# A change to a kernel

A Trainium2 kernel in raw Bass for eight cores. Each change is traced through the code before it is run; then its result is given, and at the end why.

## The inputs

From the reference program:

~~~python
kernel_name = 'mk_vit_tower_postln_d1_tok_img1024_r4_9bffa8'
~~~

The reference program's inputs, by name, type and shape, before any split over the cores:

~~~text
x: float32 [32, 3, 256, 256]
L0_tok_scharr: float32 [2, 1, 3, 3]
L0_attn_qkv_w: float32 [768, 256]
L0_attn_qkv_b: float32 [768]
L0_attn_proj_w: float32 [256, 256]
L0_attn_proj_b: float32 [256]
L0_ffn_router_weight: float32 [16, 256]
L0_ffn_e_bias: float32 [16]
L0_ffn_gate_w: float32 [16, 128, 256]
L0_ffn_up_w: float32 [16, 128, 256]
L0_ffn_down_w: float32 [16, 256, 128]
L0_ffn_sh_gate_w: float32 [256, 256]
L0_ffn_sh_up_w: float32 [256, 256]
L0_ffn_sh_down_w: float32 [256, 256]
~~~

## The kernel

This version passes the check below. Parts that the changes do not touch are left out, as marked.

~~~python
import concourse.bass as bass
from concourse import mybir
from contextlib import ExitStack
F32 = mybir.dt.float32
F32R = mybir.dt.float32r
BF16 = mybir.dt.bfloat16
ALU = mybir.AluOpType
ACT = mybir.ActivationFunctionType
AXX = mybir.AxisListType.X
AXY = mybir.AxisListType.XY
RMAX = bass.bass_isa.ReduceOp.max
P = 128
B = 32
# ... lines 14 to 16 left out
T = B * N
H, D = 16, 16
G, J = 4, 4
E, I = 16, 128
# ... lines 21 to 24 left out
OWN = B // NCORES
# ... lines 26 to 35 left out
DIRECT = [*range(OWN), B - 2, B - 1]
LATER = [n for n in range(B) if n not in DIRECT]
BATCHES = [LATER[8 * b:8 * b + 8] for b in range(4)]
# ... lines 39 to 54 left out
def quant_scalars(dve, link, mx, nmn, scale, inv, tmp, rest, done=None):
# ... lines 56 to 58 left out
    link(nc.vector.reciprocal(inv, scale))
# ... lines 60 to 63 left out
    link(nc.vector.reciprocal(rest, rest))
# ... lines 65 to 70 left out
def build(nc, x, scharr, qkv_w, qkv_b, qkv_b_col, proj_w, proj_b_col, router_t, e_bias, gate_t, up_t, down_t, out):
    hs = nc.dram_tensor("edges_scratch", (P, KC, OWN * N), F32).ap()
    qkv_s = nc.dram_tensor("qkv_scratch", (B, P, 6, N), F32).ap()
    ws = nc.dram_tensor("expert_weights_scratch", (OCH, E, CH), F32).ap()
    with ExitStack() as whole:
# ... lines 76 to 85 left out
        omx = keep("attn_max", [P, 2 * len(DIRECT) + len(BATCHES)])
        omn = keep("attn_min", [P, 2 * len(DIRECT) + len(BATCHES)])
# ... lines 88 to 99 left out
        rden_of, most_of, least_of = (k_place[2].bitcast(F32)[:, 512 * (t + 1):512 * (t + 2)] for t in range(3))
# ... lines 101 to 113 left out
        with ExitStack() as ab:
# ... lines 115 to 117 left out
            cmax = sb("cmax", [P, KC, B])
# ... lines 119 to 122 left out
            with ExitStack() as st:
# ... lines 124 to 156 left out
                HALF = B // 2
                with nc.Block() as block:
# ... lines 159 to 187 left out
                    def _(pool):
# ... lines 189 to 201 left out
                        nc.gpsimd.affine_select(out=own[:, :, :], in_=own[:, :, :], compare_op=ALU.is_ge, fill=0.0, base=0,
                                                pattern=[[-D, 2], [-32, J]], channel_multiplier=1).then_inc(s_mask, 1)
                        pool.wait_ge(s_mask, 2)
                        nc.gpsimd.affine_select(out=own[:, :, :], in_=own[:, :, :], compare_op=ALU.is_ge, fill=0.0, base=D - 1,
                                                pattern=[[D, 2], [32, J]], channel_multiplier=-1).then_inc(s_mask, 1)
# ... lines 207 to 210 left out
                        for r in range(3):
                            nc.gpsimd.memset(V[r][:, :, :, D:D + 1], 1.0)
                            nc.gpsimd.memset(V[r][:, :, :, D + 1:32], 0.0)
# ... lines 214 to 230 left out
                    def _(act):
# ... lines 232 to 241 left out
                        def high(i, a):
                            act.wait_ge(s_gray[a], i + 1)
                            act.wait_ge(s_conv[2 * a + 1], i)
                            nc.scalar.copy(gh[a][:, :, :], gray[a][:, :, :]).then_inc(s_gh[a], 1)
                        act.wait_ge(s_zero, 1)
                        for a in range(2):
                            nc.scalar.copy(gray[a][:, :, 0:C + 2:C + 1], diag[:, 0:2, 0:2]).then_inc(s_border, 1)
# ... lines 249 to 256 left out
                        nc.scalar.copy(bh[:, :, :, :], band[:, :, :, :]).then_inc(s_bh, 1)
# ... lines 258 to 379 left out
            with ExitStack() as st:
# ... lines 381 to 403 left out
                w_parts = [(k, wT[:, k, :], slice(0, 4 * P)) for k in range(KC)]
                w_parts += [(k, wT[:, 2, 2 * P * k:2 * P * k + 2 * P], slice(4 * P, 6 * P)) for k in range(KC)]
                with nc.Block() as block:
# ... lines 407 to 449 left out
                    def _(act):
                        act.wait_ge(s_cs, 2)
                        for k, ps, cols in w_parts:
                            nc.scalar.activation(whi[:, k, cols], ps, ACT.Copy, scale=csc[:, k:k + 1]).then_inc(s_wh, 1)
# ... lines 454 to 482 left out
                    def _(dve):
# ... lines 484 to 487 left out
                        nc.vector.reciprocal(cinv[:, :], csc[:, :]).then_inc(s_cs, 1)
# ... lines 489 to 492 left out
                        for q, (k, ps, cols) in enumerate(w_parts):
                            dve.wait_ge(s_wh, q + 1)
                            nc.vector.scalar_tensor_tensor(wlo[:, k, cols], ps, csc[:, k:k + 1], whi[:, k, cols].bitcast(F32),
# ... lines 496 to 530 left out
                    @block.gpsimd
                    def _(pool):
                        def excess(n, q):
                            o = over[n % 2][:, q, :, :]
                            first, second = (qk[n % QB][:, :, 2 * q + u, :] for u in range(2))
                            if n > 0:
                                pool.wait_ge(s_mm, 4 * (n - 1) + 2 * q + (2 if n < NCH - 1 else 0))
                            pool.wait_ge(s_qk, 4 * n + 2 * q + 2)
                            nc.gpsimd.tensor_tensor(o, first, second, ALU.subtract).then_inc(s_dif, 1)
                            pool.wait_ge(s_dif, 2 * n + q + 1)
                            nc.gpsimd.tensor_scalar(o, o, BIG, 0.0, ALU.min, ALU.max).then_inc(s_over, 1)
                        pool.wait_ge(s_cs, 2)
                        nc.gpsimd.tensor_scalar(xa[:, 0, :], hT[:, 0, 0:CH], cinv[:, 0:1], MAGIC, ALU.mult, ALU.add).then_inc(s_xa, 2)
                        pool.wait_ge(s_xa, 2)
                        nc.gpsimd.tensor_scalar(xr[0][:, 0, :], xa[:, 0, :], 1.0, -MAGIC, ALU.mult, ALU.add).then_inc(s_xr, 1)
                        for n in range(NCH):
                            for q in range(2):
                                excess(n, q)
                    @block.sync
                    def _(sp):
                        for n in range(NCH):
                            a = n % 2
                            sp.wait_ge(s_qk, 4 * n + 4)
                            sp.dma_start(qkv_s[2 * n:2 * n + 2, :, 0:4, :].rearrange("i p m t -> p i m t"), qk[n % QB][:, :, :, :]).then_inc(s_qst[n % QB], 16)
                            sp.wait_ge(s_vt, 2 * n + 2)
                            sp.dma_start(qkv_s[2 * n:2 * n + 2, :, 4:6, :].rearrange("i p t c -> p i t c"),
                                         vt[a][:, :, :].rearrange("p (i t) c -> p i t c", i=2)).then_inc(s_vst[a], 16)
                            if n == 2:
                                sp.wait_ge(s_qst[0], 16)
                                sp.wait_ge(s_vst[0], 16)
                                load(sp, 0)
                                load(sp, 1)
        lows = (("gate", [P, KC, NE, I]), ("up", [P, KC, NE, I]), ("down", [P, NE, C]), ("router", [P, KC, E]))
        with ExitStack() as place:
            graw, uraw, draw, rraw = (place.enter_context(nc.sbuf_tensor(f"{n}_raw", shape, F32)) for n, shape in lows)
        glo, ulo, dlo, rlo = (keep(f"{n}_lo", shape, F32R) for n, shape in lows)
        ghi, uhi, dhi, rhi = (keep(f"{n}_hi", shape, F32R) for n, shape in lows)
        def flat(t):
            if len(t.shape) == 4:
                return t[:, :, :, :].rearrange("p a e i -> p (a e i)")
            return t[:, :, :].rearrange("p a b -> p (a b)")
        s_sl, s_whi, s_ws = sem("ffn_staged"), sem("split_hi"), sem("expert_weights_stored")
        PIECES = 4
        HP = KC * NE * I // PIECES
        pieces = [(rraw, rhi, rlo, router_t, slice(0, KC * E))]
        for q in range(PIECES):
            for raw_, hi, lo, dram in ((graw, ghi, glo, gate_t), (uraw, uhi, ulo, up_t), (draw, dhi, dlo, down_t)):
                pieces.append((raw_, hi, lo, dram, slice(q * HP, q * HP + HP)))
        LOAD_FROM, SPLIT_FROM = 2, 6
        with ExitStack() as at:
            def sb(name, shape, dt=F32):
                return at.enter_context(nc.sbuf_tensor(name, shape, dt))
            def ps(name, shape, dt=F32):
                return at.enter_context(nc.psum_tensor(name, shape, dt))
            exta = sb("qkv_ext_all", [P, 2, 3])
            qinv, qrest, qtmp = (sb(n, [P, 3]) for n in ("qkv_inv", "qkv_rest", "qkv_tmp"))
            esc = sb("exp_scale", [P, 1])
            Q = [sb(f"Q{r}", [P, G, N], BF16) for r in range(3)]
            qT = [sb(f"qT{r}", [P, G, N], BF16) for r in range(3)]
            nm = [sb(f"neg_max{a}", [P, 2, H]) for a in range(2)]
            other = sb("attn_other", [P, 2, C])
            pr_ = [sb(f"probs{a}", [P, J, 2, N]) for a in range(2)]
            ot = [sb(f"ot{a}", [P, 2, N]) for a in range(2)]
            rden = [sb(f"rden{a}", [P, 2 * 2 * J]) for a in range(2)]
            pS = [ps(f"pS{a}", [P, 2, N]) for a in range(2)]
            pST = [ps(f"pST{a}", [P, 2, 2, N]) for a in range(2)]
            pO = ps("pO", [P, 2, N])
            pM = ps("pM", [P, 512])
            zT = pM[:, :].bitcast(BF16).rearrange("p (g q) -> p g q", g=G)
            s_ext, s_all, s_inv, s_qsc = (sem(n) for n in ("ext_ready", "ext_reduced", "qkv_inverses", "qkv_scales"))
            s_extT, s_rows = sem("ext_T"), sem("ext_rows_ready")
            ext_row, ext_rows = ot[0][0:6, 0, 0:1], ot[0][0:6, 1, 0:P]
            s_kr, s_k0 = sem("first_k_rounded"), sem("first_K_written")
            s_rnd, s_ki, s_qq, s_vq = (sem(n) for n in ("qkv_rounded", "k_int", "q_int", "v_int"))
            LEAD = 16
            WARM = 2
            s_only = [sem(f"single_heads_placed{r}") for r in range(2)]
            s_batch = sem("batch_scaled")
            s_S, s_red, s_hi, s_m, s_z, s_qT = (sem(n) for n in ("S_done", "S_reduced", "max_high", "max_parts", "max_T", "qT_ready"))
            s_st, s_exp, s_pv, s_ot, s_r, s_nc, s_norm = (sem(n) for n in (
# ... lines 611 to 616 stand in the diff
                @block.sync
                def _(sp):
                    def room(n):
                        sp.wait_ge(s_qq, 2 * (n - 2) + 2)
                        if n == 2:
                            sp.wait_ge(s_k0, 2)
                        else:
                            sp.wait_ge(s_ki, 2 * (n - 2))
                        sp.wait_ge(s_vq, n - 1)
                    for a in range(3):
                        sp.wait_ge(s_qst[a], 16 * len(range(a, NCH, 3)))
                    for a in range(2):
                        sp.wait_ge(s_vst[a], 16 * (NCH // 2))
                    def place(n):
                        sp.wait_ge(s_qq, 2 * n + 2)
                        if n >= 2:
                            sp.wait_ge(s_S, 16 * (n - 1))
                        for j in Q_only:
                            sp.dma_start(Q_only[j][n % 2][32 * j:32 * j + 32, :, :], Q[n % 3][32 * j:32 * j + 32, :, :]).then_inc(s_only[n % 2], 16)
                    for n in range(B):
                        place(n)
                        if n + 2 < B:
                            room(n + 2)
                            load(sp, n + 2)
                        k = n - LOAD_FROM
                        if 0 <= k < len(pieces):
                            raw_, _, _, dram, cols = pieces[k]
                            sp.dma_start(flat(raw_)[:, cols], flat(dram)[:, cols]).then_inc(s_sl, 16)
                @block.gpsimd
                def _(pool):
                    pool.wait_ge(s_inv, 1)
                    def rounds(n, parts):
                        r = n % 2
                        pool.wait_ge(s_ld[r], 16 * (n // 2 + 1))
                        for t in parts:
                            nc.gpsimd.tensor_scalar(raw[r][:, 2 * t:2 * t + 2, :], raw[r][:, 2 * t:2 * t + 2, :],
                                                    qinv[:, t:t + 1], MAGIC, ALU.mult, ALU.add).then_inc(s_rnd, 1)
                    def q_ints(n):
                        if n >= 3:
                            pool.wait_ge(s_st, 8 * (n - 2))
                        for gm in range(2):
                            nc.gpsimd.tensor_scalar(Q[n % 3][:, gm::2, :], raw[n % 2][:, 0:2, :], own1[:, gm:gm + 1], ownm[:, gm:gm + 1],
                                                    ALU.mult, ALU.add).then_inc(s_qq, 1)
                    def k_ints(n):
                        if n >= 3:
                            pool.wait_ge(s_st, 8 * (n - 2))
                        for gm in range(2):
                            nc.gpsimd.tensor_scalar(K[n % 3][:, gm::2, :], raw[n % 2][:, 2:4, :], own1[:, gm:gm + 1], kone[:, gm:gm + 1],
                                                    ALU.mult, ALU.add).then_inc(s_ki, 1)
                    def v_ints(n):
                        if n >= 3:
                            pool.wait_ge(s_pv, 4 * (n - 2))
                        nc.gpsimd.tensor_scalar(V[n % 3][:, :, :, 0:D], raw[n % 2][:, 4:6, :].rearrange("p t (h d) -> p t h d", d=D),
                                                1.0, -MAGIC, ALU.mult, ALU.add).then_inc(s_vq, 1)
                    parts_at = Tm[:, :, :, :].rearrange("p q g c -> p (q g c)").rearrange("p (a x) -> p a x", x=2 * P)[:, :, D:D + 2 * (P - D)]
                    parts_at = parts_at.rearrange("p a (s x) -> p a s x", s=2)
                    def part_of(k, m):
                        return parts_at[:, m::2, :, k:k + 32 * (J - 1) + 1:32]
                    def max_parts(n, m):
                        maxima = nm[n % 2][:, :, 8 * m:8 * m + 8].rearrange("p q (s j) -> p q s j", s=2)
                        pool.wait_ge(s_red, 16 * n + 8 * m + 8)
                        if n > 0:
                            pool.wait_ge(s_z, 2 * (n - 1) + m + 1)
                        nc.gpsimd.tensor_scalar(part_of(0, m), maxima, 1.0, 0.0, ALU.mult, ALU.add).then_inc(s_hi, 1)
                        pool.wait_ge(s_hi, 2 * n + m + 1)
                        nc.gpsimd.tensor_tensor(part_of(1, m), maxima, part_of(0, m), ALU.subtract).then_inc(s_m, 1)
# ... lines 683 to 688 stand in the diff
                    pool.wait_ge(s_rnd, 1)
                    q_ints(0)
                    rounds(1, (1,))
                    pool.wait_ge(s_rnd, 2)
                    k_ints(1)
                    rounds(0, (2,))
                    pool.wait_ge(s_rnd, 3)
                    v_ints(0)
                    rounds(1, (0,))
                    max_parts(0, 0)
                    pool.wait_ge(s_rnd, 4)
                    q_ints(1)
                    rounds(1, (2,))
                    pool.wait_ge(s_rnd, 5)
                    v_ints(1)
                    rounds(2, range(3))
                    for n in range(B):
                        max_parts(n, 1)
                        if n + 2 < B:
                            pool.wait_ge(s_rnd, 3 * n + 8)
                            k_ints(n + 2)
                            q_ints(n + 2)
                            v_ints(n + 2)
                        if n + 3 < B:
                            rounds(n + 3, (0,))
                        if n + 1 < B:
                            max_parts(n + 1, 0)
                        if n + 3 < B:
                            rounds(n + 3, (1, 2))
                        for b in range(len(BATCHES)):
                            if n == BATCHES[b][-1] + 2:
                                scale_batch(b)
                        k = n - SPLIT_FROM
                        if 0 <= k < len(pieces):
                            raw_, hi, lo, _, cols = pieces[k]
                            pool.wait_ge(s_whi, k + 1)
                            nc.gpsimd.tensor_tensor(flat(lo)[:, cols], flat(raw_)[:, cols], flat(hi).bitcast(F32)[:, cols],
                                                    ALU.subtract)
                @block.tensor
                def _(pe):
                    def S_room(n, c):
                        if c == 0:
                            if n == 0:
                                pe.wait_ge(s_k0, 2)
                            else:
                                pe.wait_ge(s_ki, 2 * n)
                            pe.wait_ge(s_qq, 2 * n + 2)
                        if 16 * n + c >= 2:
                            pe.wait_ge(s_red, 16 * n + c - 1)
                    def S_half(n, c, qt):
                        r, g, j = n % 3, c // J, head_of(c)
                        rows = slice(32 * j, 32 * j + 32)
                        return nc.tensor.matmul(pS[c % 2][:, qt, :], Q[r][rows, g, qt * P:qt * P + P], K[r][rows, g, :],
                                                start=True, stop=True)
                    def busy(c):
                        keep_clock(nc, 1, pS[c % 2][:, :, 0:160], identb, pint[:, :, 0:160])
                    def S(n, c):
                        S_room(n, c)
                        if n < WARM:
                            busy(c)
                        S_half(n, c, 0)
                        S_half(n, c, 1).then_inc(s_S, 1)
                    def S_full(n, c):
                        S_room(n, c)
                        pe.wait_ge(s_only[n % 2], 32 * (n // 2 + 1))
                        if n < WARM:
                            busy(c)
                        for qt in range(2):
                            last = nc.tensor.matmul(pS[c % 2][:, qt, :], Q_only[head_of(c)][n % 2][:, c // J, qt * P:qt * P + P], K[n % 3][:, c // J, :],
                                                    start=True, stop=True)
                        last.then_inc(s_S, 1)
                    def Z(n, m):
# ... lines 761 to 766 stand in the diff
                            for qt in range(2):
                                last = nc.tensor.transpose(zT[:, g, qt * P:qt * P + P], Tm[:, qt, g, :], identb[:, :])
                        last.then_inc(s_z, 1)
                    def ST_room(n, g, h2):
                        if g % 2 == 0 and h2 == 0:
                            pe.wait_ge(s_qT, 2 * n + g // 2 + 1)
                        if 8 * n + 2 * g + h2 >= 2:
                            pe.wait_ge(s_exp, 8 * n + 2 * g + h2 - 1)
                    def ST_part(n, g, h2, kt, j):
                        r, rows = n % 3, slice(32 * (2 * h2 + j), 32 * (2 * h2 + j) + 32)
                        return nc.tensor.matmul(pST[h2][:, j, kt, :], K[r][rows, g, kt * P:kt * P + P], qT[r][rows, g, :],
                                                start=True, stop=True)
                    def ST(n, g, h2):
                        ST_room(n, g, h2)
                        for kt in range(2):
                            for j in range(2):
                                last = ST_part(n, g, h2, kt, j)
                        last.then_inc(s_st, 1)
                    def S_and_ST(ahead, c, n, g, h2):
                        S_room(ahead, c)
                        if n < WARM:
                            busy(c)
                        S_half(ahead, c, 0)
                        ST_room(n, g, h2)
                        for j in range(2):
                            ST_part(n, g, h2, 0, j)
                        S_half(ahead, c, 1).then_inc(s_S, 1)
                        for j in range(2):
                            last = ST_part(n, g, h2, 1, j)
                        last.then_inc(s_st, 1)
                    def PV(n, g, kt):
                        r = n % 3
                        if kt == 0:
                            if g == 0:
                                pe.wait_ge(s_vq, n + 1)
                            pe.wait_ge(s_exp, 8 * n + 2 * g + 2)
                            if g % 2 == 0:
                                pe.wait_ge(s_ot, 2 * n + g // 2)
                        for j in range(J):
                            last = nc.tensor.matmul(pO[32 * j:32 * j + 32, g % 2, :], V[r][:, kt, 8 * (g // 2) + 2 * j + g % 2, :],
                                                    pr_[g % 2][:, j, kt, :], start=(kt == 0), stop=(kt == 1))
                        if kt == 1:
                            last.then_inc(s_pv, 1)
                    def R(n, h):
                        pe.wait_ge(s_ot, 2 * n + h + 1)
                        pe.wait_ge(s_qT, min(2 * n + h + 3, 2 * B))
                        if n == B - 1:
                            pe.wait_ge(s_norm, 2 * n + h)
                        for qt in range(2):
                            for g in range(2):
                                c = (qt * 2 + g) * P
                                last = nc.tensor.transpose(pM[:, c:c + P], ot[h][:, g, qt * P:qt * P + P], ident[:, :])
                        last.then_inc(s_r, 1)
                    pe.wait_ge(s_ext, 2)
                    nc.tensor.transpose(pM[0:6, 0:P], ext[:, :, :].rearrange("p e t -> p (e t)"), ident[:, :]).then_inc(s_extT, 1)
                    keep_clock(nc, 2, pST[0][:, 0, :, :], identb, pint[:, :, :])
                    pe.wait_ge(s_rows, 2)
                    nc.tensor.transpose(pM[:, 0:6], ext_rows, ident[0:6, 0:6]).then_inc(s_all, 1)
                    keep_clock(nc, 18, pST[0][:, 0, :, :], identb, pint[:, :, :])
                    order = [0, 1, 2, 3, 4, 6, 5] + list(range(7, 16))
                    for c in range(LEAD):
                        if c >= 6 and HEADS[c] in Q_only:
                            S_full(0, c)
                            continue
                        S(0, c)
                        keep_clock(nc, 2 if c < 6 else 1, pST[c % 2][:, 0, :, 0:160], identb, pint[:, :, 0:160])
                        if c == 12:
                            Z(0, 0)
                    for n in range(B):
                        for slot in range(16):
                            ahead, c = n + (slot + LEAD) // 16, (slot + LEAD) % 16
                            k = order[slot]
                            if k % 2 == 0:
                                if ahead < B:
                                    S_and_ST(ahead, c, n, k // 4, k // 2 % 2)
                                else:
                                    ST(n, k // 4, k // 2 % 2)
                            elif ahead < B:
                                S_full(ahead, c)
                            if k % 2 == 1 and k > 3:
                                PV(n, k // 4 - 1, k // 2 % 2)
                            elif k % 2 == 1 and n > 0:
                                PV(n - 1, 3, k // 2)
                            elif k % 2 == 1:
                                keep_clock(nc, 2, pO[:, :, :], identb, pint[:, :, :])
                            if slot in (0, 8) and n > 0:
                                R(n - 1, slot // 8)
                            if slot == 4:
                                Z(n, 1)
                            if slot == 12 and n + 1 < B:
                                Z(n + 1, 0)
                            if slot == 14 and n == B - 1:
                                R(n, 0)
                    PV(B - 1, 3, 0)
                    PV(B - 1, 3, 1)
                    R(B - 1, 1)
# ... lines 863 to 870 stand in the diff
                            nc.scalar.activation(pr_[g % 2][:, 2 * h2:2 * h2 + 2, :, :], pST[h2][:, :, :, :], ACT.Exp,
                                                 scale=esc[:, 0:1]).then_inc(s_exp, 1)
                    def evac(n, h):
                        act.wait_ge(s_pv, 4 * n + 2 * h + 2)
                        if n > 0:
                            act.wait_ge(s_r, 2 * n + h - 1)
                        nc.scalar.copy(ot[h][:, :, :], pO[:, :, :]).then_inc(s_ot, 1)
                    act.wait_ge(s_kr, 1)
                    nc.scalar.activation(K[0][:, 1::2, :], raw[0][:, 2:4, :], ACT.Identity, bias=kone[:, 1:2],
# ... lines 880 to 890 stand in the diff
                            raw_, hi, _, _, cols = pieces[k]
                            act.wait_ge(s_sl, 16 * (k + 1))
                            nc.scalar.copy(flat(hi)[:, cols], flat(raw_)[:, cols]).then_inc(s_whi, 1)
                        exps(n, 3)
                    evac(B - 1, 1)
                @block.vector
                def _(dve):
                    link = linker(dve)
                    for e, parts_ in enumerate((mx, nmn)):
                        last = nc.vector.tensor_reduce(ext[:, e, :], parts_[:, :, :].rearrange("p (t u) n -> p t (u n)", u=2), AXX, ALU.max)
                        last.then_inc(s_ext, 1)
                    dve.wait_ge(s_extT, 1)
                    nc.vector.reduce_max(ext_row, pM[0:6, 0:P], AXX).then_inc(s_rows, 1)
                    dve.wait_ge(s_rows, 1)
                    nc.vector.tensor_copy(ext_rows, ext_row.broadcast_to([6, P])).then_inc(s_rows, 1)
                    dve.wait_ge(s_all, 1)
                    link(nc.vector.tensor_copy(exta[:, :, :].rearrange("p e t -> p (e t)"), pM[:, 0:6]))
                    quant_scalars(dve, link, exta[:, 0, :], exta[:, 1, :], qsc[:, :], qinv[:, :], qtmp[:, :], qrest[:, :], s_inv)
                    dve.wait_ge(s_inv, 1)
                    dve.wait_ge(s_ld[0], 16)
                    nc.vector.tensor_scalar(raw[0][:, 2:4, :], raw[0][:, 2:4, :], qinv[:, 1:2], MAGIC, ALU.mult, ALU.add).then_inc(s_kr, 1)
                    dve.wait_ge(s_kr, 1)
                    nc.vector.tensor_scalar(K[0][:, 0::2, :], raw[0][:, 2:4, :], own1[:, 0:1], kone[:, 0:1],
                                            ALU.mult, ALU.add).then_inc(s_k0, 1)
                    nc.vector.scalar_tensor_tensor(esc[:, :], qsc[:, 0:1], D ** -0.5, qsc[:, 1:2], ALU.mult, ALU.mult).then_inc(s_qsc, 1)
                    def reduce(n, c):
                        h = J * (c // J) + head_of(c)
                        dve.wait_ge(s_S, 16 * n + c + 1)
                        if n >= 2 and c % 8 == 0:
                            dve.wait_ge(s_m, 2 * (n - 2) + c // 8 + 1)
                        nc.vector.tensor_reduce(nm[n % 2][:, :, h], pS[c % 2][:, :, :], AXX, ALU.max, negate=True).then_inc(s_red, 1)
                    def addq(n, m):
                        gs = slice(2 * m, 2 * m + 2)
                        dve.wait_ge(s_z, 2 * n + m + 1)
                        if n >= 3:
# ... lines 926 to 938 stand in the diff
                        out_ = attn_of(n)[:, :, P * h:P * h + P].rearrange("p t (u d) -> p t u d", d=D)
                        nc.vector.tensor_tensor_reduce(out_, src[:, :, 0:D].rearrange("p (t u) d -> p t u d", t=2),
                                                       rden[h][:, :].rearrange("p (t u) -> p t u", t=2).unsqueeze(3).broadcast_to([P, 2, 8, D]),
                                                       1.0, -BIG, ALU.mult, ALU.max, omx[:, k:k + 1]).then_inc(s_norm, 1)
                    def minimum(n, h):
                        dve.wait_ge(s_norm, 2 * n + h + 1)
# ... lines 945 to 959 stand in the diff
                        if c == 13:
                            addq(0, 0)
                    for n in range(B):
                        for slot in range(16):
                            if n + 1 < B:
                                reduce(n + 1, slot)
# ... lines 966 to 973 stand in the diff
                                if slot in (2, 10):
                                    if n - 1 in DIRECT:
# ... lines 976 to 981 stand in the diff
                                for b in range(len(BATCHES)):
                                    if n == BATCHES[b][-1] + 3 or n == B - 1 == BATCHES[b][-1] + 2:
                                        extremes(b)
                            if slot == 13 and n + 1 < B:
                                addq(n + 1, 0)
                    for h in range(2):
                        denominators(B - 1, h)
                        norm(B - 1, h)
                        minimum(B - 1, h)
                    linked(link)
        with ExitStack() as ff:
            def sb(name, shape, dt=F32):
                return ff.enter_context(nc.sbuf_tensor(name, shape, dt))
            def ps(name, shape, dt=F32):
                return ff.enter_context(nc.psum_tensor(name, shape, dt))
            eb = sb("e_bias_all", [P, E])
            oext, oexta = sb("attn_ext", [P, 2]), sb("attn_ext_all", [P, 2])
            osc, oinv, orest, otmp = (sb(n, [P, 1]) for n in ("attn_scale", "attn_inv", "attn_rest", "attn_tmp"))
            psc = sb("proj_scale_all", [P, KC])
            spread = [sb(f"weight_of_expert{a}", [P, CH]) for a in range(2)]
            lower4 = sb("lower4", [P, 4, 4])
            v_place = [V[r][:, :, :, :].rearrange("p t h d -> p (t h d)") for r in range(3)]
            edges_own = k_place[0].bitcast(F32).rearrange("p (k t) -> p k t", k=KC)
            yo, x1T = (k_place[1].bitcast(F32)[:, a * NT * C:(a + 1) * NT * C] for a in range(2))
            yo, x1T = yo.rearrange("p (t c) -> p t c", t=NT), x1T.rearrange("p (k t) -> p k t", k=KC)
            sl, sc_ = ([k_place[2].bitcast(F32)[:, a * CH:(a + 1) * CH] for a in r] for r in ((0, 1), (2, 3)))
            xh = [sb(f"h1T_hi{a}", [P, KC, CH], F32R) for a in range(2)]
            xl = [sb(f"h1T_lo{a}", [P, KC, CH], F32R) for a in range(2)]
            h1 = [v_place[a].rearrange("p (t c) -> p t c", t=NT) for a in range(2)]
            ys = v_place[2].rearrange("p (t c) -> p t c", t=NT)
            raw_place = [raw[r][:, :, :].rearrange("p a n -> p (a n)") for r in range(2)]
            oqT = raw_place[0][:, NT * E * E:].bitcast(BF16).rearrange("p (k t) -> p k t", k=KC)
            prod = [raw_place[1][:, a * CH:(a + 1) * CH] for a in range(2)]
            cT = raw_place[1][0:E, 2 * CH:3 * CH]
            oq = Tm[:, :, :, :].rearrange("p q g c -> p (q g c)").rearrange("p (t c) -> p t c", t=NT)
            st6, mv, rs = sb("ln_stats", [P, NT, 6]), sb("ln_mv", [P, NT, 2]), sb("ln_rstd", [P, NT])
            st6b, mvb, rsb = sb("ln2_stats", [P, NT, 6]), sb("ln2_mv", [P, NT, 2]), sb("ln2_rstd", [P, NT])
            sg, scb = (sb(n, [P, NT, E]) for n in ("scores", "scores_biased"))
            msk, picked = sb("scores_masked", [P, NT, E + 4]), sb("scores_picked", [P, NT, E + 4])
            top8 = sb("top_scores", [P, NT, 8])
            pmx, pmn = sb("pair_max", [P, 16, 2]), sb("pair_min", [P, 16, 2])
            g1, g2, g3, gsum, grank, gsel = (sb(n, [P, NT * 4]) for n in ("g1", "g2", "g3", "gsum", "grank", "gsel"))
            cmp4, cmp4b = sb("cmp4", [P, NT, 4, 4]), sb("cmp4b", [P, NT, 4, 4])
            comb = sb("combine", [P, NT, E])
            wsum = sb("weight_sum", [P, NT])
            mhalf = sb("minus_half", [P, NT])
            ph = [sb(f"prod_hi{a}", [P, CH], F32R) for a in range(3)]
            pl = [sb(f"prod_lo{a}", [P, CH], F32R) for a in range(3)]
            pG = [ps(f"pG{a}", [P, CH]) for a in range(2)]
            pU = [ps(f"pU{a}", [P, CH]) for a in range(2)]
            pI = ps("pI", [P, CH])
            pA = [ps(f"pA{a}", [P, 2, C]) for a in range(2)]
            pX = ps("pX", [P, CH])
            pXb = pX[:, :].bitcast(BF16)
            ORDER = list(range(E, NE)) + list(range(E))
            SHARED = NE - E
            FIRST = 2
            def attn_T_at(n, k):
                return pG[k][:, :].bitcast(BF16)[:, 0:CH] if n == 0 else pXb[:, k * CH:k * CH + CH]
            def proj_at(n, k):
                return pU[k][:, :] if n == 0 else pX[:, :]
            def tokens_at(n, h):
                return pA[h][:, :, :] if n == 0 else pX[:, :].rearrange("p (t c) -> p t c", t=2)
            def channels_at(n, k):
                return pG[k][:, :] if n == 0 else pX[:, :]
            s_own, s_eb, s_base = sem("own_edges_loaded"), sem("e_bias_loaded"), sem("edges_with_bias")
            s_ext2, s_osc, s_psc, s_cst = (sem(n) for n in ("attn_ext_ready", "attn_scales", "proj_scales", "ffn_consts"))
            s_spread = [sem(f"weights_spread{a}") for a in range(2)]
            s_extT2, s_rows2, s_all2 = (sem(n) for n in ("attn_ext_T", "attn_ext_rows", "attn_ext_reduced"))
            ext_row2, ext_rows2 = yo[0:2, 0, 0:1], yo[0:2, 1, 0:P]
            (s_oy, s_oq, s_oT, s_oTs, s_pj, s_x1, s_xn, s_mv, s_rs, s_h1, s_hT, s_xh, s_xl) = (sem(n) for n in (
                "attn_rounded", "attn_int_ready", "attn_T_done", "attn_T_ready", "proj_done", "x1_ready",
                "x1_transposed", "ln_mv_ready", "ln_rstd_ready", "h1_ready", "h1_transposed", "h1T_high", "h1T_low"))
            s_oy0, s_oq0, s_oTs0 = sem("attn_rounded_first"), sem("attn_int_first"), sem("attn_T_first")
            (s_rt, s_sig, s_cb, s_cT, s_cTs, s_route) = (sem(n) for n in (
                "router_done", "scores_ready", "combine_ready", "combine_T_done", "combine_T_ready", "route_chain"))
            (s_G, s_U, s_silu, s_t1, s_prod, s_dn, s_dn0, s_y2, s_mv2, s_rs2, s_yo, s_bn, s_bn2) = (sem(n) for n in (
                "gate_done", "up_done", "silu_ready", "silu_combined", "prod_ready", "down_done", "half_done", "y_ready",
                "ln2_mv_ready", "ln2_rstd_ready", "out_ready", "ln_chain", "ln2_chain"))
            s_out = [sem(f"out_stored{h}") for h in range(2)]
            s_ph, s_plo = sem("prod_hi_ready"), sem("prod_lo_ready")
            s_pw, s_pw2 = sem("power_chain"), sem("power2_chain")
            HT = NT // 2
            with nc.Block() as block:
                @block.sync
                def _(sp):
                    sp.dma_start(edges_own[:, :, :], hs).then_inc(s_own, 16)
# ... lines 1069 to 1091 left out
                def _(pool):
# ... lines 1093 to 1107 left out
                    def quant(n):
                        tiles = slice(n * NT, n * NT + NT)
# ... lines 1110 to 1148 left out
                def _(act):
                    act.wait_ge(s_oT, 1)
                    nc.scalar.copy(oqT[:, 0, :], attn_T_at(0, 0)).then_inc(s_oTs0, 1)
                    def evacT(n):
                        act.wait_ge(s_oT, n + 1)
                        act.wait_ge(s_pj, n * KC)
                        nc.scalar.copy(oqT[:, :, :], pXb.rearrange("p (k t) -> p k t", k=KC)).then_inc(s_oTs, 1)
                    def x_high(n, k):
                        act.wait_ge(s_hT, n * KC + k + 1)
                        nc.scalar.copy(xh[n % 2][:, k, :], channels_at(n, k)).then_inc(s_xh, 1)
# ... lines 1159 to 1166 left out
                    def high(q):
# ... lines 1168 to 1170 left out
                        nc.scalar.copy(ph[q % 3][:, :], prod[q % 2][:, :]).then_inc(s_ph, 1)
# ... lines 1172 to 1315 left out
                def _(dve):
# ... lines 1317 to 1388 left out
                    def weights(n, c):
# ... lines 1390 to 1393 left out
                        c(nc.vector.reciprocal(wsum[:, :], wsum[:, :]))
# ... lines 1395 to 1434 left out
                    for n in range(OCH):
                        for i in range(NE):
                            q = n * NE + i
                            dve.wait_ge(s_silu, q + 1)
                            src = sl[q % 2]
                            if i >= SHARED:
# ... lines 1441 to 1449 left out
                                src = sc_[q % 2]
# ... lines 1451 to 1453 left out
                            nc.vector.tensor_tensor(prod[q % 2][:, :], src[:, :], pU[q % 2][:, :], ALU.mult).then_inc(s_prod, 1)
# ... lines 1455 to 1493 left out
def kernel(**inputs):
# ... lines 1495 to 1503 left out
    arrays = {
        "x": np.ascontiguousarray(a["x"].reshape(B, 3, 2, P, C).transpose(0, 3, 1, 2, 4)),
# ... lines 1506 to 1523 left out
~~~

## The check

Each version is built for the chip and then run in the instruction-level simulator with its race detector on. The run must end, and the outputs must be finite and agree with the reference within bounds. A version can fail by a data race, a semaphore race, a deadlock, NaN or inf, wrong values, a read of memory that it has not written, or a refusal by the build. The simulator fills memory that was never written with NaN and refuses most reads of bytes that still belong to an earlier tile.

## Change 1, to the kernel above

~~~diff
--- before.py
+++ after.py
@@ -611,6 +611,9 @@
                 "ST_done", "exp_done", "PV_done", "ot_ready", "R_done", "norm_chain", "norm_done"))
             def head_of(c):
                 return HEADS[c]
+            def cols_of(n, h):
+                k = 32 * (LATER.index(n) % 16) + 16 * h
+                return slice(k, k + 16)
             def attn_of(n):
                 return attn_own[:, 2 * n:2 * n + 2, :] if n < OWN else other[:, :, :]
             with nc.Block() as block:
@@ -683,6 +686,7 @@
                     def scale_batch(b):
                         cols = slice(256 * (b % 2), 256 * (b % 2) + 32 * len(BATCHES[b]))
                         pool.wait_ge(s_norm, 2 * BATCHES[b][-1] + 2)
+                        pool.wait_ge(s_batch, 3 * b + 1)
                         nc.gpsimd.tensor_tensor(most_of[:, cols], most_of[:, cols], rden_of[:, cols], ALU.mult).then_inc(s_batch, 1)
                         nc.gpsimd.tensor_tensor(least_of[:, cols], least_of[:, cols], rden_of[:, cols], ALU.mult).then_inc(s_batch, 1)
                     rounds(0, (0,))
@@ -761,6 +765,7 @@
                         pe.wait_ge(s_m, 2 * n + m + 1)
                         if 2 * n + m >= 3:
                             pe.wait_ge(s_norm, 2 * n + m - 2)
+                            pe.wait_ge(s_nc, 2 * n + m - 2)
                         if 2 * n + m == 2:
                             pe.wait_ge(s_qT, 1)
                         for g in (2 * m, 2 * m + 1):
@@ -863,8 +868,15 @@
                     keep_clock(nc, 10, pST[0][:, 0, :, :], identb, pint[:, :, :])
                 @block.scalar
                 def _(act):
-                    def exps(n, g):
-                        for h2 in range(2):
+                    src = pM[:, :].rearrange("p (u e) -> p u e", e=32)
+                    def sums(n, h):
+                        act.wait_ge(s_r, 2 * n + h + 1)
+                        k = LATER.index(n)
+                        if k >= 16 and k % 8 == 0:
+                            act.wait_ge(s_batch, 3 * (k // 8 - 1))
+                        nc.scalar.copy(rden_of[:, cols_of(n, h)], src[:, :, D]).then_inc(s_nc, 1)
+                    def exps(n, g, halves=range(2)):
+                        for h2 in halves:
                             act.wait_ge(s_st, 8 * n + 2 * g + h2 + 1)
                             if 4 * n + g >= 2:
                                 act.wait_ge(s_pv, 4 * n + g - 1)
@@ -880,11 +892,17 @@
                                          scale=own1[:, 1:2]).then_inc(s_k0, 1)
                     act.wait_ge(s_qsc, 1)
                     for n in range(B):
-                        exps(n, 0)
+                        exps(n, 0, (0,))
+                        if n - 1 in LATER:
+                            sums(n - 1, 0)
+                        exps(n, 0, (1,))
                         if n > 0:
                             evac(n - 1, 1)
                         exps(n, 1)
-                        exps(n, 2)
+                        exps(n, 2, (0,))
+                        if n - 1 in LATER:
+                            sums(n - 1, 1)
+                        exps(n, 2, (1,))
                         evac(n, 0)
                         k = n - SPLIT_FROM
                         if 0 <= k < len(pieces):
@@ -926,13 +944,13 @@
                             dve.wait_ge(s_st, 8 * (n - 2))
                         nc.vector.tensor_tensor(qT[n % 3][:, gs, :], zT[:, gs, :], Q[n % 3][:, gs, :], ALU.add).then_inc(s_qT, 1)
                     src = pM[:, :].rearrange("p (u e) -> p u e", e=32)
-                    def cols_of(n, h):
-                        k = 32 * (LATER.index(n) % 16) + 16 * h
-                        return slice(k, k + 16)
                     def denominators(n, h):
                         dve.wait_ge(s_r, 2 * n + h + 1)
-                        o = rden[h][:, :] if n in DIRECT else rden_of[:, cols_of(n, h)]
-                        nc.vector.reciprocal(o, src[:, :, D]).then_inc(s_nc, 1)
+                        nc.vector.reciprocal(rden[h][:, :], src[:, :, D]).then_inc(s_nc, 1)
+                    def inverted(b):
+                        cols = slice(256 * (b % 2), 256 * (b % 2) + 32 * len(BATCHES[b]))
+                        dve.wait_ge(s_nc, 2 * BATCHES[b][-1] + 2)
+                        nc.vector.reciprocal(rden_of[:, cols], rden_of[:, cols]).then_inc(s_batch, 1)
                     def norm(n, h):
                         dve.wait_ge(s_nc, 2 * n + h + 1)
                         k = 2 * DIRECT.index(n) + h
@@ -945,15 +963,16 @@
                         k = 2 * DIRECT.index(n) + h
                         nc.vector.tensor_reduce(omn[:, k:k + 1], attn_of(n)[:, :, P * h:P * h + P], AXY, ALU.min)
                     def most(n, h):
+                        dve.wait_ge(s_r, 2 * n + h + 1)
                         nc.vector.reduce_max(most_of[:, cols_of(n, h)], src[:, :, 0:D], AXX)
                     def least(n, h):
                         nc.vector.tensor_reduce(least_of[:, cols_of(n, h)], src[:, :, 0:D], AXX, ALU.min).then_inc(s_norm, 1)
                     def extremes(b):
                         cols = slice(256 * (b % 2), 256 * (b % 2) + 32 * len(BATCHES[b]))
                         k = 2 * len(DIRECT) + b
-                        dve.wait_ge(s_batch, 2 * b + 1)
+                        dve.wait_ge(s_batch, 3 * b + 2)
                         nc.vector.reduce_max(omx[:, k:k + 1], most_of[:, cols], AXX)
-                        dve.wait_ge(s_batch, 2 * b + 2)
+                        dve.wait_ge(s_batch, 3 * b + 3)
                         nc.vector.tensor_reduce(omn[:, k:k + 1], least_of[:, cols], AXX, ALU.min)
                     for c in range(LEAD):
                         reduce(0, c)
@@ -966,8 +985,8 @@
                             if n > 0:
                                 h = slot // 8
                                 if slot in (1, 9):
-                                    denominators(n - 1, h)
                                     if n - 1 in DIRECT:
+                                        denominators(n - 1, h)
                                         norm(n - 1, h)
                                     else:
                                         most(n - 1, h)
@@ -976,6 +995,10 @@
                                         minimum(n - 1, h)
                                     else:
                                         least(n - 1, h)
+                            if slot == 3:
+                                for b in range(len(BATCHES)):
+                                    if n == BATCHES[b][-1] + 2:
+                                        inverted(b)
                             if slot == 5:
                                 addq(n, 1)
                             if slot == 6:
~~~

### Trace

**Step 1. Hunks in order.**
1. `cols_of` moves to the enclosing scope with the same formula.
2. Pool `scale_batch` adds `wait_ge(s_batch, 3 * b + 1)`.
3. PE `Z` adds a wait on `s_nc`.
4. ACT gains `src` (a view of `pM`) and `sums`, which copies 16 denominators into `rden_of` and increments `s_nc`. `exps` gains `halves`.
5. The ACT loop splits `exps(n, 0)` and `exps(n, 2)` around `sums`.
6. DVE `denominators` becomes DIRECT only, and `inverted(b)` inverts a batch in place and increments `s_batch`.
7. `most` gains a wait on `s_r`, and `extremes` uses 3 counts per batch.
8. `denominators` is called only for DIRECT images.
9. `inverted` is called in slot 3.

**Step 2. Sets and columns.** NCORES is 8 by the task text, so `OWN` = 4. DIRECT = 0..3, 30, 31 and LATER = 4..29. The batches are 4..11, 12..19, 20..27 and 28..29. `cols_of(4,0)` is 0:16, `cols_of(11,1)` is 240:256, `cols_of(19,1)` is 496:512, and n = 20 returns to 0:16. Batch 3 has 2 images, k = 24 and 25, so columns 256:320; `inverted(3)` takes 256:256+64, the same. Every column it reads is written by `sums`, so no unwritten word is met.

**Step 3. Operands.** `src[:, :, D]` is a [P,16] fp32 view of PSUM with step 32, and the destination is [P,16] fp32 in SBUF. ScalarE may read PSUM. The two-dimensional slices of `rden_of` used by `inverted` have identical input and output. The name `src` is set inside `_(act)` before use. Legal.

**Step 4. Can PE overwrite `pM` before ACT has read it?** In PE trip i: slot 0 is R(i-1,0), slot 4 is Z(i,1), slot 8 is R(i-1,1), slot 12 is Z(i+1,0). Z(i,1) waits `s_nc >= 2i-1`, which is the count left by the reader of R(i-1,0). Z(i+1,0) waits `s_nc >= 2i`, the reader of R(i-1,1). For i = 5: R(4,0) gives `s_r` = 9, `sums(4,0)` raises `s_nc` to 9, and Z(5,1) waits 9. R(4,1) follows Z in PE order, then `sums(4,1)` gives 10 and Z(6,0) waits 10. At i = 30, Z(31,0) waits 60, the count of `sums(29,1)`. At i = 31 slot 12 has no Z; R(31,0) waits `s_norm >= 62`, and `norm(30,1)` had waited `s_nc >= 62`. The DVE readers are covered by the existing `s_norm` wait, since `least` follows `most` on a FIFO engine. Each overwrite is held back.

**Step 5. `s_nc` now has two incrementing engines. Can their increments mix?** DVE gives 1..8, ACT 9..60, DVE 61..64. First handover: `sums(4,0)` needs R(4,0), issued behind Z(5,0), which waited `s_nc >= 8`. Second: `denominators(30,0)` needs R(30,0), behind Z(31,0), which waited 60. Both handovers are ordered through PE, and no wait can be met by the wrong increment.

**Step 6. `s_batch`.** Per batch: `inverted` gives 3b+1, Pool gives 3b+2 and 3b+3. Batch 0: DVE n = 13 slot 3 gives 1, Pool trip 13 waits 1 and gives 2 and 3, and DVE n = 14 waits 2 then 3. `inverted(1)` is at n = 21, `extremes(1)` at 22. `inverted(2)` is at 29, `extremes(2)` at 30 (waits 8 and 9). `inverted(3)` is at 31 slot 3, after it. Each new DVE increment therefore follows a wait for the previous batch's full count. The slot of `extremes` is taken as 6, from the trailing context `if slot == 6:`; at n = 31, `extremes(3)` waits 11 and 12, after `inverted(3)` gave 10.

**Step 7. Reuse of `rden_of`.** `sums(20,0)` has k = 16 and waits `s_batch >= 3`, so both Pool reads of batch 0 are done. `sums(28,0)` has k = 24 and waits 6, covering batch 1. In the other direction, `inverted(b)` waits `s_nc >= 2*last+2`: 24 for b = 0, exactly `sums(11,1)`, and 60 for b = 3. Pool then reads only after 3b+1. `most_of` and `least_of` are rewritten for n = 20 on DVE, after `extremes(0)` on the same engine at n = 14. The chain closes for both halves.

**Step 8. Deadlock, first half.** ACT trip i: `exps(i,0,(0,))` needs ST of slot 0. `sums(i-1,0)` needs R(i-1,0) in slot 0, which waits `s_ot >= 2i-1` (evac of the previous trip) and `s_qT >= 2i+1` (addq in DVE trip i-1, slot 13). PE slot 4 needs `s_exp >= 8i+1`, given before `sums`, and then `s_nc` from `sums`. PE slot 2 needs of ACT only `s_exp >= 8i`. No cycle.

**Step 9. Deadlock, second half.** `exps(i,2,(0,))` needs `s_st >= 8i+5`, slot 8's ST, and `s_pv >= 4i+1`, PV in slot 7. `sums(i-1,1)` needs R in slot 8, which needs `s_ot >= 2i` from the `evac(i-1,1)` already issued, and `s_qT >= 2i+2` from addq in DVE slot 5. That addq needs Z(i,1), slot 4. PE slot 10 comes after R. Again no cycle.

**Step 10. Pool and DVE at the end.** Pool trip 31 runs `max_parts(31,1)`, with reduces finished in DVE trip 30 and `s_z >= 62` from Z(30,1), then waits 10 from DVE slot 3. DVE slot 3 needs nothing from Pool beyond its earlier work. DVE slot 5 needs Z(31,1), fed by that `max_parts`. The queue drains.

**Step 11. Removed waits.** `denominators` used to place the `s_r` wait ahead of `most`. `most` now carries `dve.wait_ge(s_r, 2 * n + h + 1)`, and `least` follows in order. `norm` still follows `denominators` for every DIRECT image, the two tail calls for 31 included.

**Step 12. Do ACT and DVE read bank `pM` together?** Yes: `sums(n,h)` and `most(n,h)` both start from the same `s_r` count, and nothing orders them. The Trainium skill's PSUM page says a ScalarE read with a VectorE read on one bank and quadrant collides on the chip. The check runs in a simulator with a race detector; two reads are no ordinary data race. In the passing code, ACT reads `wT[:, 2, 256:512]` while DVE, released by `s_wh` = 3, may read `wT[:, 2, 0:256]`. If `wT` is PSUM (its allocation is left out) that is the same kind of read pair, which suggests read pairs are not reported. This is evidence, not proof, so the risk stays open.

**Step 13. Values.** The copy is fp32 and the reciprocal is the same function on the same words, only later. Nothing alters the numbers.

**Step 14. Weighing.** Ordering, counts, reuse and progress all close. The riskiest new access is ACT's read of `pM`; its overwrite is closed by `pe.wait_ge(s_nc, 2 * n + m - 2)`. The remaining doubt is the read pair on one bank, which would be reported as B. The forecast is a pass.

Verdict before the run: it passes the check (chance of passing: 80 in 100).

### Result

The version failed with a data race.

~~~text
PsumBankConflict: PSUM bank conflict (core 0): DVE READ(pM) and the earlier Activation READ(pM) both use PSUM bank 7, partitions 0-31, and nothing orders them: the earlier instruction is Activation instruction #302 and engine DVE is only synchronized with Activation instructions through #299.
Prior Instruction I-10397 : ACT TensorCopy wait:S[R_done]>=9 out=[dt.float32@K2_set+512:[[2048, 128], [1, 16]]] in=[dt.float32@pM_set+16:[[512, 128], [32, 16]]]  update:S[norm_chain]++1
Current Instruction I-11657 : DVE TensorReduce wait:S[R_done]>=9 out=[dt.float32@K2_set+1024:[[2048, 128], [1, 16]]] in=[dt.float32@pM_set:[[512, 128], [32, 16], [1, 16]]] op=AluOpType.max axis=AxisListType.X 
~~~

## Trying a fix

Step 12 found this fault: `sums(4, 0)` (Activation #302) and `most(4, 0)` on DVE both start at `R_done` 9 in PSUM bank 7. A repair must order them; the ACT read already signals through `norm_chain`, so `most` can wait for that count.

~~~diff
--- before.py
+++ after.py
@@ -965,4 +965,5 @@
                     def most(n, h):
                         dve.wait_ge(s_r, 2 * n + h + 1)
+                        dve.wait_ge(s_nc, 2 * n + h + 1)
                         nc.vector.reduce_max(most_of[:, cols_of(n, h)], src[:, :, 0:D], AXX)
                     def least(n, h):
~~~

`sums(n, h)` raises `s_nc` to exactly 2n+h+1, so `most` and `least` follow its read. The next ACT read follows through `s_norm`, Z and R. The new risk is a cycle: `sums(n-1, 1)` needs PE slots 2 to 8, which need DVE reduces up to slot 6 and `addq` in slot 5, all before slot 9. `sums(n-1, 0)` needs only slot 0. Later `s_nc` counts stay ordered, so a pass is likely. Chance of passing: 91 in 100.

The patched version passed the check.

The run confirms the cure: ACT's copy and DVE's reads of `pM` are now ordered. The patched version was not run on a chip. The patch gives up the overlap of those reads, and `most` now also waits behind the half of `exps` that ACT runs before `sums`. The `s_r` wait kept in `most` is redundant, since the count in `s_nc` comes after that of `s_r`. No other printed pair of reads of `pM` needs the same mending.

## Why change 1 failed

The rule that decides the case is on the Trainium skill's PSUM page: two engines may not use one bank and quadrant at the same time, reads against reads included, and disjoint columns do not help. Before the change all readers of an image's result in `pM`, `denominators` with `most` and `least` or with `norm`, stood on DVE, so no second engine read it.

A chip can meet the fault whenever the two reads overlap in time: with overlapping streams the page measured this ScalarE/VectorE read pair raising `PSUM_COLLISION` on 20 of 20 executes, and says that colliding readers mostly get wrong data. This kernel on a chip is not run.

The trace in hindsight. Step 12 found the exact pair and left the risk open, but it leaned to the false view that the race detector does not report read pairs. The support was an inference from `wT`, whose memory the trace itself called unprinted, so it could show nothing about the detector.

The PSUM page, which step 12 itself cited, says to guard by bank × quadrant, not by address. Nothing printed exempted read pairs from the check.

What step 11 says of the waits holds, but it looked only at the order after PE: the `s_r` wait in `most` does not replace what the removed `denominators` call also did, which was to keep the denominator read on DVE's own queue. Step 14's "Ordering, counts, reuse and progress all close" contradicts the risk that step 12 left open. The counts recomputed in steps 4 and 6 hold: 9 for Z(5,1), 60 for Z(31,0), and 8 and 9 for `extremes(2)`. The progress argued in steps 8 to 10 also survives the wait that the patched version adds.

To carry over. When a change moves a PSUM access to another engine, check that the two engines' accesses to that bank and quadrant are ordered against each other, even if both are reads and their columns are disjoint; a shared wait on the producer does not order them.
